# A change to a kernel

A Trainium2 kernel in raw Bass. Each change is traced through the code before it is run; then its result is given, and at the end why.

## The inputs

The reference program's inputs, by name, type and shape:

~~~text
x: float32 [625, 256]
src: int32 [20000]
dst: int32 [20000]
L0_gnn_W_l: float32 [256, 256]
L0_gnn_W_r: float32 [256, 256]
L0_gnn_b_r: float32 [256]
L0_mix_Wqkv: float32 [768, 256]
L0_mix_bqkv: float32 [768]
L0_mix_Wproj: float32 [256, 256]
L0_mix_bproj: float32 [256]
L0_mix_temperature: float32 [1, 8, 1, 1]
L0_ffn_W1: float32 [256, 1024]
L0_ffn_b1: float32 [1024]
L0_ffn_Wg: float32 [1024, 8]
L0_ffn_bg: float32 [8]
L0_ffn_Wd: float32 [8, 1024, 256]
L0_ffn_bd: float32 [8, 256]
~~~

## The kernel

This version passes the check below. Parts that the changes do not touch are left out, as marked.

~~~python
from contextlib import ExitStack
import concourse.bass as bass
from concourse import mybir
F32 = mybir.dt.float32
F16 = mybir.dt.float16
BF16 = mybir.dt.bfloat16
I32 = mybir.dt.int32
U32 = mybir.dt.uint32
ALU = mybir.AluOpType
ACT = mybir.ActivationFunctionType
AX = mybir.AxisListType
P = 128
LN_EPS = 1e-5
NORM_EPS = 1e-12
def gps_layer(nc, x, src, dst, w_qkv, b_qkv, w_lr, b_r, w_proj, b_proj, temp,
              w1, b1, wg, bg, wd, bd, rows_sorted, out):
    N, C = x.shape
    TP = 125
    T = N // TP
    KC = C // P
    NCH = src.shape[1]
    GC = 10
    NG = NCH // GC
    OHW = TP * (T - 1) + P
    H = temp.shape[1]
    D = C // H
    HG = P // D
    SC2 = float(D) ** 0.5
    SC = SC2 ** 0.5
    HID = w1.shape[2]
    KH = HID // P
    E = bg.shape[1]
    HALF = [(0, (N + 1) // 2), ((N + 1) // 2, N)]
    HW = HALF[0][1]
    BANK = 512
    SPLIT = [(0, BANK), (BANK, N)]
    assert N == T * TP and NG * GC == NCH and NG % 2 == 0 and H == 2 * HG
    with ExitStack() as ctx:
        def sb(name, shape, dt=F32):
            return ctx.enter_context(nc.sbuf_tensor(name, shape, dt))
        def sem(name):
            return ctx.enter_context(nc.semaphore(name))
        ps = ctx.enter_context(nc.psum_tensor("ps", [P, 8, BANK], F32))
        psf = ps[:, :, :].rearrange("p b n -> p (b n)")
        x_sb = sb("x_sb", [TP, T, C])
        src_i = sb("src_i", [TP, NCH], I32)
        dst_i = sb("dst_i", [TP, NCH], I32)
        wqkv_sb = sb("wqkv_sb", [P, KC, 3 * C])
        bqkv_sb = sb("bqkv_sb", [1, 3 * C])
        wlr_sb = sb("wlr_sb", [P, KC, 2 * C])
        wproj_sb = sb("wproj_sb", [P, KC, C])
        br_sb = sb("br_sb", [TP, C])
        bproj_sb = sb("bproj_sb", [TP, C])
        temp_sb = sb("temp_sb", [TP, H])
        w1_sb = sb("w1_sb", [P, KC, HID])
# ... lines 56 to 58 left out
        WD = E * KH * C
        OH = 2 * 2 * GC * OHW // 2
        BIG = 2 * KH * N
        LATE = -(-(OH - BIG) // (KH * C))
# ... lines 63 to 66 left out
        ident = sb("ident", [P, P])
        blk = sb("blk", [P, P])
        identh = sb("identh", [P, P], F16)
        node_ids = sb("node_ids", [TP, OHW], F16)
        ids_m1 = sb("ids_m1", [TP, OHW], F16)
        ones_c = sb("ones_c", [P, P])
# ... lines 73 to 77 left out
        src_f = sb("src_f", [TP, NCH])
        dst_f = sb("dst_f", [TP, NCH])
# ... lines 80 to 84 left out
        at_sb = sb("at_sb", [P, T * N])
        qk_sb = sb("qk_sb", [P, 2560])
        oh = mem[0:TP, WD + BIG - OH:WD + BIG].bitcast(BF16).rearrange("p (b w j n) -> p b w j n", b=2, w=2, j=GC)
# ... lines 88 to 93 left out
        RW = rows_sorted.shape[1]
        row = sb("row", [TP, T, RW])
        x2 = row[:, :, 0:C]
        x2n = row[:, :, C:2 * C]
        selp = row[:, :, 2 * C:2 * C + E]
        node = row[:, :, 2 * C + E]
        bn = sb("bn", [TP, T, 6])
        mv = sb("mv", [TP, T, 2])
        rstd = sb("rstd", [TP, T])
        xn = x2n
        xnT = sb("xnT", [P, KC, N])
        xb = sb("xb", [TP, T, C])
        qk = qk_sb[0:TP, :].rearrange("p (t c) -> p t c", t=T)
        sq = at_sb[0:TP, 0:T * 2 * C].rearrange("p (t c) -> p t c", t=T)
# ... lines 108 to 111 left out
        MA = sb("MA", [P, 2, P])
        ks = sb("ks", [P, 2])
        vs = sb("vs", [P, 2])
        NGB = 4
        g = qk_sb[0:TP, 0:NGB * 2 * HW].rearrange("p (b i n) -> p b i n", b=NGB, i=2)
        yT = sb("yT", [P, 2, N])
        uq = yT
        AT = at_sb[0:TP, :].rearrange("p (s n) -> p s n", s=T)
        cnt = sb("cnt", [TP, T])
        x2nT = xnT
        lg = sb("lg", [TP, T, E])
        mx = sb("mx", [TP, T])
        ex = sb("ex", [TP, T, E])
        se = sb("se", [TP, T])
# ... lines 126 to 131 left out
        pos_f = sb("pos_f", [TP, T])
# ... lines 133 to 141 left out
        in_bqkv = sem("in_bqkv")
# ... lines 143 to 149 left out
        pool_const = sem("pool_const")
# ... lines 151 to 153 left out
        flag_sum = sem("flag_sum")
        flags_ready = sem("flags_ready")
        oh_ready = sem("oh_ready")
        steps_ready = sem("steps_ready")
        half_ready = sem("half_ready")
        st_ps = sem("st_ps")
        A_left = sem("A_left")
        st_copied_a = sem("st_copied_a")
        st_copied_v = sem("st_copied_v")
        hl_ready = sem("hl_ready")
        oh_free = sem("oh_free")
        var_ready = sem("var_ready")
        std_ready = sem("std_ready")
        xn_ready = sem("xn_ready")
        xT_ps = sem("xT_ps")
        xT_ready = sem("xT_ready")
        qkv_ps = sem("qkv_ps")
        qkv_copied = sem("qkv_copied")
# ... lines 172 to 189 left out
        rp_ps = sem("rp_ps")
        x2_ready = sem("x2_ready")
# ... lines 192 to 200 left out
        rows_back = sem("rows_back")
        esum_ps = sem("esum_ps")
        eflags_ready = sem("eflags_ready")
        selT_ps = sem("selT_ps")
# ... lines 205 to 209 left out
        AW = TP + 1
        def a_block(s, t):
            return ps[:, s, AW * t:AW * (t + 1)] if t < 4 else ps[:, 5 + s // 4, AW * (s % 4):AW * (s % 4 + 1)]
        def count_parts():
            for s in range(T):
                yield tiles(AT[:, s, 0:4 * TP]), ps[0:TP, s, 0:4 * AW].rearrange("p (t n) -> p t n", n=AW)
            yield AT[:, 0:4, 4 * TP:N], ps[0:TP, 5, 0:4 * AW].rearrange("p (t n) -> p t n", n=AW)
            yield AT[:, 4, 4 * TP:N], ps[0:TP, 6, 0:AW]
        ACT_STEPS = (5, 6)
        def wide(b):
            return psf[:, BANK * b:BANK * b + T * P].rearrange("p (t n) -> p t n", n=P)[:, :, 0:TP]
        def wide_h(b):
            return ps[:, b, :].bitcast(F16)[:, 0:T * P].rearrange("p (t n) -> p t n", n=P)[:, :, 0:TP]
        ST_BANKS = (6, 7, 4, 5)
        def tiles(row):
            return row.rearrange("p (t n) -> p t n", n=TP)
        units = [(hg, hf, m, pr) for hg in range(2) for hf in range(2) for m in range(T) for pr in range(2)]
        SLOTS = 3
        block = ctx.enter_context(nc.Block())
        @block.sync
        def _(sp):
            sp.dma_start(src_i[:, :], src).then_inc(in_e, 16)
            sp.dma_start(dst_i[:, :], dst).then_inc(in_e, 16)
            sp.dma_start(wqkv_sb[:, :, :], w_qkv).then_inc(in_wqkv, 16)
            sp.dma_start(bqkv_sb[:, :], b_qkv).then_inc(in_bqkv, 16)
            sp.dma_start(wlr_sb[:, :, :], w_lr).then_inc(in_wlr, 16)
            sp.dma_start(br_sb[:, :], b_r.partition_broadcast(TP)).then_inc(in_bias, 16)
            sp.dma_start(bproj_sb[:, :], b_proj.partition_broadcast(TP)).then_inc(in_bias, 16)
            sp.dma_start(temp_sb[:, :], temp.partition_broadcast(TP)).then_inc(in_bias, 16)
            sp.dma_start(wproj_sb[:, :, :], w_proj).then_inc(in_wproj, 16)
            sp.dma_start(w1_sb[:, :, :], w1).then_inc(in_w1, 16)
            sp.dma_start(b1_sb[:, :], b1).then_inc(in_gate, 16)
            sp.dma_start(wg_sb[:, :, :], wg).then_inc(in_gate, 16)
            sp.dma_start(bg_sb[:, :], bg.partition_broadcast(TP)).then_inc(in_gate, 16)
            sp.dma_start(bd_sb[:, :], bd).then_inc(in_bd, 16)
            for e in range(E):
                if e == E - LATE:
                    sp.wait_ge(A_done, 1)
                sp.dma_start(wd_sb[:, e, :, :], wd[:, e, :, :]).then_inc(in_wd, 16)
            sp.wait_ge(rows_sent, 16 * T)
            sp.dma_start(row[:, :, :], rows_sorted.rearrange("(t p) c -> p t c", p=TP)).then_inc(rows_back, 16)
        @block.gpsimd
        def _(pool):
            made = [0]
            def step(ins):
                made[0] += 1
                ins.then_inc(pool_chain, 1)
                pool.wait_ge(pool_chain, made[0])
# ... lines 258 to 269 left out
            step(nc.gpsimd.tensor_copy(identh[:, :], ident[:, :]))
            nc.gpsimd.memset(zeros[:, :], 0.0).then_inc(pool_const, 1)
            step(nc.gpsimd.iota(erank[:, :], pattern=[[-1, E]], base=E, channel_multiplier=0,
                                allow_small_or_imprecise_dtypes=True))
# ... lines 274 to 280 left out
            step(nc.gpsimd.affine_select(out=tri[:, :], in_=tri[:, :], compare_op=ALU.is_gt, fill=0.0,
                                         base=0, pattern=[[1, TP]], channel_multiplier=-1))
            nc.gpsimd.memset(z[:, :, C:C + 1], 1.0).then_inc(pool_const, 1)
            pool.wait_ge(in_x, 16)
            pool.wait_ge(in_bias, 48)
# ... lines 286 to 289 left out
            nc.gpsimd.iota(node, pattern=[[TP, T]], base=0, channel_multiplier=1,
                           allow_small_or_imprecise_dtypes=True).then_inc(pool_const, 1)
            for t in range(T):
                pool.wait_ge(scales_ready, 1)
# ... lines 294 to 301 left out
                ins.then_inc(hl_ready, 1)
            pool.wait_ge(pool_const, 3)
            pool.wait_ge(pos_ready, 1)
            for t in range(T):
                nc.gpsimd.indirect_dma_start(rows_sorted, bass.IndirectOffsetOnAxis(pos[:, t:t + 1], 0),
                                             row[:, t, :], None).then_inc(rows_sent, 16)
            for t in range(T):
                pool.wait_ge(acc_ready, T * E + t + 1)
                nc.gpsimd.indirect_dma_start(out, bass.IndirectOffsetOnAxis(node_u[:, t:t + 1], 0),
                                             x2[:, t, :], None).then_inc(out_sent, 16)
            pool.wait_ge(out_sent, 16 * T)
        @block.scalar
        def _(act):
            act.dma_start(x_sb[:, :, :], x.rearrange("(t p) c -> p t c", p=TP)).then_inc(in_x, 16)
            act.wait_ge(var_ready, 1)
            nc.scalar.activation(rstd[:, :], rstd[:, :], ACT.Sqrt).then_inc(std_ready, 1)
            for c in range(KC):
                act.wait_ge(xT_ps, c + 1)
                nc.scalar.copy(tiles(xnT[:, c, :]), wide(2 * c)).then_inc(xT_ready, 1)
            for t in range(T):
                act.wait_ge(qkv_ps, t + 1)
                nc.scalar.copy(qk[:, t, :], ps[0:TP, 6 + t % 2, :])
                nc.scalar.activation(sq[:, t, :], ps[0:TP, 6 + t % 2, :], ACT.Square)
                nc.scalar.copy(v[:, t, :], ps[0:TP, 4 + t % 2, 0:C])
                if t == 0:
                    act.wait_ge(pool_const, 2)
                nc.scalar.copy(z[:, t, 0:C], ps[0:TP, 4 + t % 2, C:2 * C]).then_inc(qkv_copied, 1)
            act.wait_ge(half_ready, 1)
            def steps(first, last):
                with act.Fori(first, last) as i:
                    for b in range(2):
                        act.wait_ge(oh_free, 2 * i + b + 1)
                        for j in range(ACT_STEPS[b]):
                            col = i * (2 * GC) + (b * GC + j)
                            ins = nc.scalar.activation(oh[:, b, 1, j, :], ids_m1[:, :], ACT.Sign,
                                                       bias=half_dst[:, bass.ds(col, 1)])
                        ins.then_inc(steps_ready, 1)
            steps(0, 1)
            act.wait_ge(norm_sq, 1)
            nc.scalar.activation(nrm[:, 0, :, :], nrm[:, 0, :, :], ACT.Sqrt, scale=SC2)
            nc.scalar.activation(nrm[:, 1, :, :], nrm[:, 1, :, :], ACT.Sqrt).then_inc(norm_sd, 1)
            steps(1, NG // 2)
            act.wait_ge(A_done, 1)
            for counts, sums in count_parts():
                nc.scalar.copy(counts, sums[..., 0:TP]).then_inc(A_left, 1)
            for c in range(2):
                act.wait_ge(qkT_ps, c + 1)
                nc.scalar.copy(tiles(qT[:, c, :]), wide(2 * c)).then_inc(qkT_copied, 1)
            for n in range(0, 2 * H, 2):
                act.wait_ge(st_ps, n + 1)
                nc.scalar.copy(tiles(st[:, n % 2, n // 2, :]), wide_h(ST_BANKS[n % 4])).then_inc(st_copied_a, 1)
            for u, (hg, hf, m, pr) in enumerate(units):
                lo, hi = HALF[hf]
                w = hi - lo
                act.wait_ge(s_ps, u + 1)
                if u >= NGB:
                    act.wait_ge(g_used, (u - NGB) // 2 + 1)
                b = 2 * (u % SLOTS)
                nc.scalar.activation(g[:, u % NGB, :, 0:w], ps[0:TP, b:b + 2, 0:w], ACT.Square,
                                     bias=sc2_col[0:TP, :]).then_inc(g_ready, 1)
            act.wait_ge(var_ready, 2)
            nc.scalar.activation(rstd[:, :], rstd[:, :], ACT.Sqrt).then_inc(std_ready, 1)
            for c in range(KC):
                act.wait_ge(xT_ps, KC + c + 1)
                nc.scalar.copy(tiles(x2nT[:, c, :]), wide(2 * c)).then_inc(xT_ready, 1)
            act.wait_ge(in_gate, 48)
            def hidden(again):
                for k in range(KH):
                    act.wait_ge(f_ps, again * KH + k + 1)
                    nc.scalar.activation(hT[:, k, :], psf[:, 1024 * (k % 2):1024 * (k % 2) + N], ACT.Gelu,
                                         bias=b1_sb[:, k:k + 1]).then_inc(h_ready, 1)
            hidden(0)
            act.wait_ge(ex_in, 1)
            nc.scalar.activation(ex[:, :, :], lg[:, :, :], ACT.Exp).then_inc(ex_ready, 1)
            for c in range(KC):
                act.wait_ge(xT_ps, 2 * KC + c + 1)
                nc.scalar.copy(tiles(x2nT[:, c, :]), wide(2 * c)).then_inc(xT_ready, 1)
            hidden(1)
        @block.vector
        def _(dve):
            made = [0]
            def step(ins):
                made[0] += 1
                ins.then_inc(dve_chain, 1)
                dve.wait_ge(dve_chain, made[0])
# ... lines 387 to 389 left out
            step(nc.vector.tensor_copy(dst_f[:, :], dst_i[:, :]))
            nc.vector.tensor_scalar(half_dst[:, :], dst_f[:, :], -1.0, 0.5, ALU.mult, ALU.add).then_inc(half_ready, 1)
            dve.wait_ge(pool_chain, 3)
            step(nc.vector.tensor_tensor(ge, dst_f[:, None, :].broadcast_to([TP, T + 1, NCH]),
                                         thr[:, :, None].broadcast_to([TP, T + 1, NCH]), ALU.is_ge))
            step(nc.vector.tensor_tensor(inr, ge[:, 0:T, :], ge[:, 1:T + 1, :], ALU.subtract))
            nc.vector.tensor_reduce(in_tile[:, :, :], inr.rearrange("p k (g j) -> p k g j", j=GC),
                                    AX.X, ALU.add).then_inc(flag_rows, 1)
            dve.wait_ge(in_x, 16)
            for t in range(T):
                step(nc.vector.bn_stats(bn[:, t, :], x_sb[:, t, :]))
                step(nc.vector.bn_aggr(mv[:, t, :], bn[:, t, :]))
            nc.vector.tensor_scalar(rstd[:, :], mv[:, :, 1], LN_EPS, None, ALU.add).then_inc(var_ready, 1)
            dve.wait_ge(flag_sum, 1)
            dve.wait_ge(pool_chain, 3 + T)
# ... lines 405 to 410 left out
            nc.vector.tensor_copy(flags[:, :], flag_g[:, :]).then_inc(flags_ready, 1)
            dve.wait_ge(std_ready, 1)
            step(nc.vector.reciprocal(rstd[:, :], rstd[:, :]))
            for t in range(T):
                ins = nc.vector.tensor_scalar(xn[:, t, :], x_sb[:, t, :], mv[:, t, 0:1], rstd[:, t:t + 1],
                                              ALU.subtract, ALU.mult)
            ins.then_inc(xn_ready, 1)
            def fill(first, last):
                with dve.Fori(first, last) as i:
                    for b in range(2):
                        dve.wait_ge(oh_free, 2 * i + b + 1)
                        for j in range(GC):
                            col = i * (2 * GC) + (b * GC + j)
                            ins = nc.vector.tensor_scalar(oh[:, b, 0, j, :], node_ids[:, :],
                                                          src_f[:, bass.ds(col, 1)], None, ALU.is_equal)
                            if j >= ACT_STEPS[b]:
                                ins = nc.vector.tensor_scalar(oh[:, b, 1, j, :], ids_m1[:, :],
                                                              dst_f[:, bass.ds(col, 1)], 2.0, ALU.is_ge, ALU.mult)
                        ins.then_inc(oh_ready, 1)
            fill(0, 1)
            dve.wait_ge(qkv_copied, T)
            for w in range(2):
                ins = nc.vector.tensor_reduce(
                    nrm[:, w, :, :], sq[:, :, w * C:(w + 1) * C].rearrange("p t (h d) -> p t h d", d=D),
                    AX.X, ALU.add)
            ins.then_inc(norm_sq, 1)
            fill(1, 2)
# ... lines 438 to 441 left out
            nc.vector.scalar_tensor_tensor(nrm[:, 0, :, :], nrm[:, 0, :, :], SC2,
                                           temp_sb[:, None, :].broadcast_to([TP, T, H]), ALU.mult, ALU.mult)
            nc.vector.tensor_scalar(nrm[:, 1, :, :], nrm[:, 1, :, :], SC, None, ALU.mult).then_inc(scales_ready, 1)
            fill(2, NG // 2)
            for n, (counts, sums) in enumerate(count_parts()):
                dve.wait_ge(A_left, n + 1)
                nc.vector.tensor_tensor(counts, sums[..., 1:AW], counts, ALU.subtract).then_inc(A_copied, 1)
            dve.wait_ge(m_ps, 1)
            for hg in range(2):
# ... lines 451 to 455 left out
            for n in range(1, 2 * H, 2):
                dve.wait_ge(st_ps, n + 1)
                nc.vector.tensor_copy(tiles(st[:, n % 2, n // 2, :]), wide_h(ST_BANKS[n % 4])).then_inc(st_copied_v, 1)
            for hg in range(2):
                dve.wait_ge(u_ps, hg + 1)
# ... lines 461 to 463 left out
            for hg in range(2):
                dve.wait_ge(n_ps, hg + 1)
                nc.vector.tensor_scalar(rn[:, hg, :], psf[:, 1024 * hg:1024 * hg + N],
                                        2.0 * N * SC2 * SC2, None, ALU.add).then_inc(n_ready, 1)
            dve.wait_ge(n_ready, 2)
            for hg in range(2):
                step(nc.vector.reciprocal(rn[:, hg, :], rn[:, hg, :]))
            for k in range(4):
                hg, (lo, hi) = k // 2, HALF[k % 2]
                dve.wait_ge(g_used, T * (k + 1))
                nc.vector.scalar_tensor_tensor(yT[:, hg, lo:hi], ps[:, 6 + k % 2, 0:hi - lo], vs[:, hg:hg + 1],
                                               rn[:, hg, lo:hi], ALU.add, ALU.mult).then_inc(y_ready, 1)
            dve.wait_ge(xb_ready, 1)
            for t in range(T):
                dve.wait_ge(rp_ps, t + 1)
                a = ps[0:TP, 2 * (t % 2), :]
                r = ps[0:TP, 2 * (t % 2) + 1, :]
                step(nc.vector.tensor_scalar(cnt[:, t:t + 1], a[:, C:C + 1], 2.0, None, ALU.max))
                step(nc.vector.reciprocal(cnt[:, t:t + 1], cnt[:, t:t + 1]))
                step(nc.vector.scalar_tensor_tensor(x2[:, t, :], a[:, 0:C], cnt[:, t:t + 1], xb[:, t, :],
                                                    ALU.mult, ALU.add))
                nc.vector.tensor_tensor(x2[:, t, :], x2[:, t, :], r[:, 0:C], ALU.add).then_inc(x2_ready, 1)
                dve.wait_ge(x2_ready, t + 1)
                step(nc.vector.bn_stats(bn[:, t, :], x2[:, t, :]))
                step(nc.vector.bn_aggr(mv[:, t, :], bn[:, t, :]))
            nc.vector.tensor_scalar(rstd[:, :], mv[:, :, 1], LN_EPS, None, ALU.add).then_inc(var_ready, 1)
            dve.wait_ge(std_ready, 2)
            step(nc.vector.reciprocal(rstd[:, :], rstd[:, :]))
            for t in range(T):
                ins = nc.vector.tensor_scalar(x2n[:, t, :], x2[:, t, :], mv[:, t, 0:1], rstd[:, t:t + 1],
                                              ALU.subtract, ALU.mult)
            ins.then_inc(xn_ready, 1)
            dve.wait_ge(lg_ps, 1)
            dve.wait_ge(in_gate, 48)
            step(nc.vector.tensor_tensor(lg[:, :, :], ps[0:TP, 4, 0:T * E].rearrange("p (t e) -> p t e", e=E),
                                         bg_sb[:, None, :].broadcast_to([TP, T, E]), ALU.add))
            step(nc.vector.tensor_reduce(mx[:, :], lg[:, :, :], AX.X, ALU.max))
            mxb = mx[:, :, None].broadcast_to([TP, T, E])
            nc.vector.tensor_tensor(lg[:, :, :], lg[:, :, :], mxb, ALU.subtract).then_inc(ex_in, 1)
            dve.wait_ge(ex_in, 1)
            step(nc.vector.scalar_tensor_tensor(eq[:, :, :], lg[:, :, :], 0.0,
# ... lines 505 to 507 left out
            nc.vector.tensor_tensor(eq[:, :, :], eq[:, :, :], rk[:, :, None].broadcast_to([TP, T, E]),
                                    ALU.is_equal).then_inc(rank_in, 1)
            dve.wait_ge(rank_in, 1)
            dve.wait_ge(ex_ready, 1)
# ... lines 512 to 519 left out
            step(nc.vector.tensor_tensor(at_e[:, :, :], inc[:, :, :], tot[:, :, :], ALU.subtract))
            step(nc.vector.tensor_tensor(at_e[:, :, :], at_e[:, :, :], pre, ALU.add))
            step(nc.vector.tensor_tensor(at_e[:, :, :], at_e[:, :, :], eq[:, :, :].rearrange("p t e -> p e t"),
                                         ALU.mult))
            step(nc.vector.tensor_reduce(pos_f[:, :], at_e[:, :, :].rearrange("p e t -> p t e"), AX.X, ALU.add))
            nc.vector.tensor_copy(pos[:, :], pos_f[:, :]).then_inc(pos_ready, 1)
            dve.wait_ge(rows_back, 16)
            nc.vector.tensor_copy(node_u[:, :], node)
            dve.wait_ge(esum_ps, 1)
            step(nc.vector.tensor_scalar(eflag_f[:, :, :], ps[0:1, 4, 64:64 + T * E].rearrange(
                "p (t e) -> p t e", e=E), 0.0, None, ALU.is_gt))
            step(nc.vector.tensor_tensor(eflag_f[:, :, :], eflag_f[:, :, :],
                                         bits[:, :, None].broadcast_to([1, T, E]), ALU.mult))
            step(nc.vector.tensor_reduce(eflag_g[:, :], eflag_f[:, :, :].rearrange("p t e -> p e t"),
                                         AX.X, ALU.add))
            nc.vector.tensor_copy(eflags[:, :], eflag_g[:, :]).then_inc(eflags_ready, 1)
            dve.wait_ge(selT_ps, 1)
            nc.vector.tensor_copy(tiles(selT[:, :]), wide(5)[0:E]).then_inc(selT_ready, 1)
            for t in range(T):
                dve.wait_ge(bd_ps, t + 1)
                nc.vector.tensor_tensor(x2[:, t, :], x2[:, t, :], ps[0:TP, t, 0:C], ALU.add
                                        ).then_inc(acc_ready, 1)
            with dve.Fori(0, E) as e:
                for t in range(T):
                    dve.wait_ge(e_ps, e * T + (t + 1))
                    dve.wait_ge(acc_ready, e * T + (t + 1))
                    nc.vector.scalar_tensor_tensor(x2[:, t, :], ps[0:TP, t, 0:C],
                                                   row[:, t, bass.ds(e + 2 * C, 1)], x2[:, t, :],
                                                   ALU.mult, ALU.add).then_inc(acc_ready, 1)
        @block.tensor
        def _(pe):
            mm = nc.tensor.matmul
            pe.sem_inc(oh_free, 2)
            pe.wait_ge(pool_const, 1)
            pe.wait_ge(flag_rows, 1)
            mm(ps[0:1, 6, 0:T * NG], ones_c[0:TP, 0:1], in_tile[:, :, :].rearrange("p k g -> p (k g)"),
               start=True, stop=True).then_inc(flag_sum, 1)
            pe.wait_ge(xn_ready, 1)
            for c in range(KC):
                for t in range(T):
                    ins = nc.tensor.transpose(wide(2 * c)[:, t, :], xn[:, t, P * c:P * (c + 1)], ident[0:TP, 0:TP])
                ins.then_inc(xT_ps, 1)
            pe.wait_ge(in_wqkv, 16)
            pe.wait_ge(in_bqkv, 16)
            pe.wait_ge(in_wlr, 16)
            pe.wait_ge(xT_ready, KC)
            for t in range(T):
                if t >= 2:
                    pe.wait_ge(qkv_copied, t - 1)
                own = slice(TP * t, TP * (t + 1))
                for c in range(KC):
                    mm(ps[0:TP, 6 + t % 2, :], xnT[:, c, own], wqkv_sb[:, c, 0:2 * C], start=(c == 0), stop=False)
                mm(ps[0:TP, 6 + t % 2, :], ones_c[0:1, 0:TP], bqkv_sb[:, 0:2 * C], start=False, stop=True)
                b = 4 + t % 2
                for c in range(KC):
                    mm(ps[0:TP, b, 0:C], xnT[:, c, own], wqkv_sb[:, c, 2 * C:3 * C], start=(c == 0), stop=False)
                mm(ps[0:TP, b, 0:C], ones_c[0:1, 0:TP], bqkv_sb[:, 2 * C:3 * C], start=False, stop=True)
                for c in range(KC):
                    ins = mm(ps[0:TP, b, C:2 * C], xnT[:, c, own], wlr_sb[:, c, 0:C], start=(c == 0),
                             stop=(c == KC - 1))
                ins.then_inc(qkv_ps, 1)
            pe.wait_ge(qkv_copied, T)
            pe.wait_ge(flags_ready, 1)
            for b in range(7):
                mm(ps[:, b, :], zeros[:, 0:P], zeros[:, :], start=True, stop=False, skip_group_check=True)
            with pe.Fori(0, NG // 2) as i:
                for b in range(2):
                    has = pe.value_load(flags[0:1, bass.ds(i * 2 + b, 1)])
                    pe.wait_ge(oh_ready, 2 * i + b + 1)
                    pe.wait_ge(steps_ready, 2 * i + b + 1)
                    for t in range(T):
# ... lines 591 to 596 left out
                    mm(ps[:, 6, 256:384], zeros[:, 0:P], zeros[:, 0:P], start=False, stop=False,
                       skip_group_check=True).then_inc(oh_free, 1)
            for b in range(7):
                ins = mm(ps[:, b, 0:2], zeros[:, 0:P], zeros[:, 0:2], start=False, stop=True, skip_group_check=True)
            ins.then_inc(A_done, 1)
            pe.wait_ge(hl_ready, T)
            for c in range(2):
# ... lines 604 to 606 left out
                ins.then_inc(qkT_ps, 1)
            pe.wait_ge(pool_const, 2)
            pe.wait_ge(A_copied, T + 2)
            for hg in range(2):
# ... lines 611 to 647 left out
            def scores(u):
                hg, hf, m, pr = units[u]
                lo, hi = HALF[hf]
                if u >= SLOTS:
                    pe.wait_ge(g_ready, u - SLOTS + 1)
                for i in range(2):
                    h = HG * hg + 2 * pr + i
                    ins = mm(ps[0:TP, 2 * (u % SLOTS) + i, 0:hi - lo], st[:, 1, h, TP * m:TP * (m + 1)],
                             st[:, 0, h, lo:hi], start=True, stop=True)
                ins.then_inc(s_ps, 1)
# ... lines 658 to 683 left out
            for t in range(T):
                if t >= 2:
                    pe.wait_ge(x2_ready, t - 1)
                own = slice(TP * t, TP * (t + 1))
                b = 2 * (t % 2)
                for s in range(T):
                    mm(ps[0:TP, b, 0:C + 1], AT[:, s, own], z[:, s, :], start=(s == 0), stop=(s == T - 1))
                for c in range(KC):
                    mm(ps[0:TP, b + 1, 0:C], xnT[:, c, own], wlr_sb[:, c, C:2 * C], start=(c == 0), stop=False)
                for c in range(KC):
                    ins = mm(ps[0:TP, b + 1, 0:C], yT[:, c, own], wproj_sb[:, c, :], start=False,
                             stop=(c == KC - 1))
                ins.then_inc(rp_ps, 1)
            def hidden(again):
                for c in range(KC):
                    for t in range(T):
                        ins = nc.tensor.transpose(wide(2 * c)[:, t, :], x2n[:, t, P * c:P * (c + 1)],
                                                  ident[0:TP, 0:TP])
                    ins.then_inc(xT_ps, 1)
                if again:
                    selp2 = row[:, :, 2 * C:2 * C + E]
                    for t in range(T):
                        ins = mm(ps[0:1, 4, 64 + E * t:64 + E * (t + 1)], ones_c[0:TP, 0:1], selp2[:, t, :],
                                 start=True, stop=True)
                    ins.then_inc(esum_ps, 1)
                    for t in range(T):
                        ins = nc.tensor.transpose(wide(5)[0:E, t, :], selp2[:, t, :], ident[0:TP, 0:TP])
                    ins.then_inc(selT_ps, 1)
                pe.wait_ge(xT_ready, (2 + again) * KC)
                for k in range(KH):
                    if k >= 2:
                        pe.wait_ge(h_ready, again * KH + k - 1)
                    for lo, hi in SPLIT:
                        for c in range(KC):
                            ins = mm(psf[:, 1024 * (k % 2) + lo:1024 * (k % 2) + hi],
                                     w1_sb[:, c, P * k:P * (k + 1)], x2nT[:, c, lo:hi],
                                     start=(c == 0), stop=(c == KC - 1))
                    ins.then_inc(f_ps, 1)
            pe.wait_ge(xn_ready, 2)
            pe.wait_ge(in_w1, 16)
            hidden(0)
            pe.wait_ge(in_gate, 48)
            pe.wait_ge(h_ready, KH)
            for t in range(T):
                for k in range(KH):
                    ins = mm(ps[0:TP, 4, E * t:E * (t + 1)], hT[:, k, TP * t:TP * (t + 1)], wg_sb[:, k, :],
                             start=(k == 0), stop=(k == KH - 1))
            ins.then_inc(lg_ps, 1)
            pe.wait_ge(rank_in, 1)
            sel = eq[:, :, :].rearrange("p t e -> p (t e)")
            mm(ps[0:TP, 5, 0:T * E], tri[:, :], sel, start=True, stop=True)
            mm(ps[0:TP, 6, 0:T * E], ones_c[0:TP, 0:TP], sel, start=True, stop=True).then_inc(rank_ps, 1)
            pe.wait_ge(rows_back, 16)
            hidden(1)
            pe.wait_ge(h_ready, 2 * KH)
            pe.wait_ge(selT_ready, 1)
            pe.wait_ge(in_bd, 16)
            for t in range(T):
                mm(ps[0:TP, t, 0:C], selT[:, TP * t:TP * (t + 1)], bd_sb[:, :],
                   start=True, stop=True).then_inc(bd_ps, 1)
            pe.wait_ge(in_wd, 16 * E)
            pe.wait_ge(eflags_ready, 1)
            with pe.Fori(0, E) as e:
                has = pe.value_load(eflags[0:1, bass.ds(e, 1)])
                for t in range(T):
# ... lines 749 to 754 left out
                    with pe.Else():
                        mm(ps[0:TP, t, 0:C], zeros[:, 0:TP], zeros[:, 0:C], start=True, stop=True).then_inc(e_ps, 1)
_OUT = (625, 256)
def kernel(**inputs):
# ... lines 759 to 761 left out
    a = {k: np.asarray(v) for k, v in inputs.items()}
    def rows(w, k):
        return np.ascontiguousarray(w.reshape(k, 128, -1).transpose(1, 0, 2))
    tp = 125
# ... lines 766 to 784 left out
    args = [nc.dram_tensor(f"in_{n}", v.shape, mybir.dt.from_np(v.dtype), kind="ExternalInput").ap()
            for n, v in arrays.items()]
    out = nc.dram_tensor("out_0", _OUT, F32, kind="ExternalOutput").ap()
    rows_sorted = nc.dram_tensor("rows_sorted", (625, 521), F32, kind="Internal").ap()
# ... lines 789 to 792 left out
~~~

## The check

Each version is built for the chip and then run in the instruction-level simulator with its race detector on. The run must end, and the outputs must be finite and agree with the reference within bounds. A version can fail by a data race, a semaphore race, a deadlock, NaN or inf, wrong values, a read of memory that it has not written, or a refusal by the build. The simulator fills memory that was never written with NaN and refuses most reads of bytes that still belong to an earlier tile.

## Change 1, to the kernel above

~~~diff
--- before.py
+++ after.py
@@ -46,7 +46,7 @@
         src_i = sb("src_i", [TP, NCH], I32)
         dst_i = sb("dst_i", [TP, NCH], I32)
         wqkv_sb = sb("wqkv_sb", [P, KC, 3 * C])
-        bqkv_sb = sb("bqkv_sb", [1, 3 * C])
+        bqkv_sb = sb("bqkv_sb", [TP, 3 * C])
         wlr_sb = sb("wlr_sb", [P, KC, 2 * C])
         wproj_sb = sb("wproj_sb", [P, KC, C])
         br_sb = sb("br_sb", [TP, C])
@@ -116,6 +116,9 @@
         g = qk_sb[0:TP, 0:NGB * 2 * HW].rearrange("p (b i n) -> p b i n", b=NGB, i=2)
         yT = sb("yT", [P, 2, N])
         uq = yT
+        PW = N + N % 2
+        perm = at_sb[0:TP, 0:T * PW // 2].bitcast(BF16).rearrange("p (t n) -> p t n", t=T)
+        xs = qk_sb[0:TP, 0:3 * T * C // 2].bitcast(BF16).rearrange("p (i t c) -> p i t c", i=3, t=T)
         AT = at_sb[0:TP, :].rearrange("p (s n) -> p s n", s=T)
         cnt = sb("cnt", [TP, T])
         x2nT = xnT
@@ -157,6 +160,15 @@
         steps_ready = sem("steps_ready")
         half_ready = sem("half_ready")
         st_ps = sem("st_ps")
+        z_copied = sem("z_copied")
+        sq_ready = sem("sq_ready")
+        var2_ready = sem("var2_ready")
+        std2_ready = sem("std2_ready")
+        xn2_ready = sem("xn2_ready")
+        x2T_ps = sem("x2T_ps")
+        x2T_ready = sem("x2T_ready")
+        xs_ready = sem("xs_ready")
+        perm_ready = sem("perm_ready")
         A_left = sem("A_left")
         st_copied_a = sem("st_copied_a")
         st_copied_v = sem("st_copied_v")
@@ -220,6 +232,8 @@
             return psf[:, BANK * b:BANK * b + T * P].rearrange("p (t n) -> p t n", n=P)[:, :, 0:TP]
         def wide_h(b):
             return ps[:, b, :].bitcast(F16)[:, 0:T * P].rearrange("p (t n) -> p t n", n=P)[:, :, 0:TP]
+        def x2T_bank(t):
+            return psf[:, 4 * BANK:].rearrange("p (c n) -> p c n", c=KC)[:, :, P * t:P * t + TP]
         ST_BANKS = (6, 7, 4, 5)
         def tiles(row):
             return row.rearrange("p (t n) -> p t n", n=TP)
@@ -231,7 +245,7 @@
             sp.dma_start(src_i[:, :], src).then_inc(in_e, 16)
             sp.dma_start(dst_i[:, :], dst).then_inc(in_e, 16)
             sp.dma_start(wqkv_sb[:, :, :], w_qkv).then_inc(in_wqkv, 16)
-            sp.dma_start(bqkv_sb[:, :], b_qkv).then_inc(in_bqkv, 16)
+            sp.dma_start(bqkv_sb[:, :], b_qkv.partition_broadcast(TP)).then_inc(in_bqkv, 16)
             sp.dma_start(wlr_sb[:, :, :], w_lr).then_inc(in_wlr, 16)
             sp.dma_start(br_sb[:, :], b_r.partition_broadcast(TP)).then_inc(in_bias, 16)
             sp.dma_start(bproj_sb[:, :], b_proj.partition_broadcast(TP)).then_inc(in_bias, 16)
@@ -318,14 +332,12 @@
             for c in range(KC):
                 act.wait_ge(xT_ps, c + 1)
                 nc.scalar.copy(tiles(xnT[:, c, :]), wide(2 * c)).then_inc(xT_ready, 1)
+            act.wait_ge(pool_const, 2)
             for t in range(T):
                 act.wait_ge(qkv_ps, t + 1)
-                nc.scalar.copy(qk[:, t, :], ps[0:TP, 6 + t % 2, :])
-                nc.scalar.activation(sq[:, t, :], ps[0:TP, 6 + t % 2, :], ACT.Square)
-                nc.scalar.copy(v[:, t, :], ps[0:TP, 4 + t % 2, 0:C])
-                if t == 0:
-                    act.wait_ge(pool_const, 2)
-                nc.scalar.copy(z[:, t, 0:C], ps[0:TP, 4 + t % 2, C:2 * C]).then_inc(qkv_copied, 1)
+                nc.scalar.copy(z[:, t, 0:C], ps[0:TP, 4 + t % 2, C:2 * C]).then_inc(z_copied, 1)
+                act.wait_ge(qkv_copied, t + 1)
+                nc.scalar.activation(sq[:, t, :], qk[:, t, :], ACT.Square).then_inc(sq_ready, 1)
             act.wait_ge(half_ready, 1)
             def steps(first, last):
                 with act.Fori(first, last) as i:
@@ -359,11 +371,12 @@
                 b = 2 * (u % SLOTS)
                 nc.scalar.activation(g[:, u % NGB, :, 0:w], ps[0:TP, b:b + 2, 0:w], ACT.Square,
                                      bias=sc2_col[0:TP, :]).then_inc(g_ready, 1)
-            act.wait_ge(var_ready, 2)
-            nc.scalar.activation(rstd[:, :], rstd[:, :], ACT.Sqrt).then_inc(std_ready, 1)
-            for c in range(KC):
-                act.wait_ge(xT_ps, KC + c + 1)
-                nc.scalar.copy(tiles(x2nT[:, c, :]), wide(2 * c)).then_inc(xT_ready, 1)
+            for t in range(T):
+                act.wait_ge(var2_ready, t + 1)
+                nc.scalar.activation(rstd[:, t:t + 1], rstd[:, t:t + 1], ACT.Sqrt).then_inc(std2_ready, 1)
+            for t in range(T):
+                act.wait_ge(x2T_ps, t + 1)
+                nc.scalar.copy(x2nT[:, :, TP * t:TP * (t + 1)], x2T_bank(t)).then_inc(x2T_ready, 1)
             act.wait_ge(in_gate, 48)
             def hidden(again):
                 for k in range(KH):
@@ -374,8 +387,8 @@
             act.wait_ge(ex_in, 1)
             nc.scalar.activation(ex[:, :, :], lg[:, :, :], ACT.Exp).then_inc(ex_ready, 1)
             for c in range(KC):
-                act.wait_ge(xT_ps, 2 * KC + c + 1)
-                nc.scalar.copy(tiles(x2nT[:, c, :]), wide(2 * c)).then_inc(xT_ready, 1)
+                act.wait_ge(xT_ps, KC + c + 1)
+                nc.scalar.copy(x2nT[:, c, :], psf[:, 1024 * c:1024 * c + N]).then_inc(xT_ready, 1)
             hidden(1)
         @block.vector
         def _(dve):
@@ -415,20 +428,31 @@
                 ins = nc.vector.tensor_scalar(xn[:, t, :], x_sb[:, t, :], mv[:, t, 0:1], rstd[:, t:t + 1],
                                               ALU.subtract, ALU.mult)
             ins.then_inc(xn_ready, 1)
+            def fill_chunk(b, j, col):
+                ins = nc.vector.tensor_scalar(oh[:, b, 0, j, :], node_ids[:, :], src_f[:, bass.ds(col, 1)], None,
+                                              ALU.is_equal)
+                if j >= ACT_STEPS[b]:
+                    ins = nc.vector.tensor_scalar(oh[:, b, 1, j, :], ids_m1[:, :], dst_f[:, bass.ds(col, 1)], 2.0,
+                                                  ALU.is_ge, ALU.mult)
+                if j == GC - 1:
+                    ins.then_inc(oh_ready, 1)
             def fill(first, last):
                 with dve.Fori(first, last) as i:
                     for b in range(2):
                         dve.wait_ge(oh_free, 2 * i + b + 1)
                         for j in range(GC):
-                            col = i * (2 * GC) + (b * GC + j)
-                            ins = nc.vector.tensor_scalar(oh[:, b, 0, j, :], node_ids[:, :],
-                                                          src_f[:, bass.ds(col, 1)], None, ALU.is_equal)
-                            if j >= ACT_STEPS[b]:
-                                ins = nc.vector.tensor_scalar(oh[:, b, 1, j, :], ids_m1[:, :],
-                                                              dst_f[:, bass.ds(col, 1)], 2.0, ALU.is_ge, ALU.mult)
-                        ins.then_inc(oh_ready, 1)
-            fill(0, 1)
-            dve.wait_ge(qkv_copied, T)
+                            fill_chunk(b, j, i * (2 * GC) + (b * GC + j))
+            dve.wait_ge(in_bqkv, 16)
+            dve.wait_ge(oh_free, 2)
+            for t in range(T):
+                dve.wait_ge(qkv_ps, t + 1)
+                nc.vector.tensor_tensor(qk[:, t, :], ps[0:TP, 6 + t % 2, :], bqkv_sb[:, 0:2 * C], ALU.add)
+                dve.wait_ge(z_copied, t + 1)
+                nc.vector.tensor_tensor(v[:, t, :], ps[0:TP, 4 + t % 2, 0:C], bqkv_sb[:, 2 * C:3 * C], ALU.add
+                                        ).then_inc(qkv_copied, 1)
+                for n in range(2 * GC * t // T, 2 * GC * (t + 1) // T):
+                    fill_chunk(n // GC, n % GC, n)
+            dve.wait_ge(sq_ready, T)
             for w in range(2):
                 ins = nc.vector.tensor_reduce(
                     nrm[:, w, :, :], sq[:, :, w * C:(w + 1) * C].rearrange("p t (h d) -> p t h d", d=D),
@@ -474,25 +498,32 @@
                 nc.vector.scalar_tensor_tensor(yT[:, hg, lo:hi], ps[:, 6 + k % 2, 0:hi - lo], vs[:, hg:hg + 1],
                                                rn[:, hg, lo:hi], ALU.add, ALU.mult).then_inc(y_ready, 1)
             dve.wait_ge(xb_ready, 1)
-            for t in range(T):
-                dve.wait_ge(rp_ps, t + 1)
-                a = ps[0:TP, 2 * (t % 2), :]
-                r = ps[0:TP, 2 * (t % 2) + 1, :]
-                step(nc.vector.tensor_scalar(cnt[:, t:t + 1], a[:, C:C + 1], 2.0, None, ALU.max))
-                step(nc.vector.reciprocal(cnt[:, t:t + 1], cnt[:, t:t + 1]))
-                step(nc.vector.scalar_tensor_tensor(x2[:, t, :], a[:, 0:C], cnt[:, t:t + 1], xb[:, t, :],
-                                                    ALU.mult, ALU.add))
-                nc.vector.tensor_tensor(x2[:, t, :], x2[:, t, :], r[:, 0:C], ALU.add).then_inc(x2_ready, 1)
-                dve.wait_ge(x2_ready, t + 1)
-                step(nc.vector.bn_stats(bn[:, t, :], x2[:, t, :]))
-                step(nc.vector.bn_aggr(mv[:, t, :], bn[:, t, :]))
-            nc.vector.tensor_scalar(rstd[:, :], mv[:, :, 1], LN_EPS, None, ALU.add).then_inc(var_ready, 1)
-            dve.wait_ge(std_ready, 2)
-            step(nc.vector.reciprocal(rstd[:, :], rstd[:, :]))
-            for t in range(T):
-                ins = nc.vector.tensor_scalar(x2n[:, t, :], x2[:, t, :], mv[:, t, 0:1], rstd[:, t:t + 1],
-                                              ALU.subtract, ALU.mult)
-            ins.then_inc(xn_ready, 1)
+            for t in range(T + 1):
+                if t < T:
+                    dve.wait_ge(rp_ps, t + 1)
+                    a = ps[0:TP, 2 * (t % 2), :]
+                    rest = ps[0:TP, 2 * (t % 2) + 1, :]
+                    step(nc.vector.tensor_scalar(cnt[:, t:t + 1], a[:, C:C + 1], 2.0, None, ALU.max))
+                    step(nc.vector.reciprocal(cnt[:, t:t + 1], cnt[:, t:t + 1]))
+                    step(nc.vector.scalar_tensor_tensor(x2[:, t, :], a[:, 0:C], cnt[:, t:t + 1], xb[:, t, :],
+                                                        ALU.mult, ALU.add))
+                    nc.vector.tensor_tensor(x2[:, t, :], x2[:, t, :], rest[:, 0:C], ALU.add).then_inc(x2_ready, 1)
+                    dve.wait_ge(x2_ready, t + 1)
+                    step(nc.vector.bn_stats(bn[:, t, :], x2[:, t, :]))
+                    step(nc.vector.bn_aggr(mv[:, t, :], bn[:, t, :]))
+                    nc.vector.tensor_scalar(rstd[:, t:t + 1], mv[:, t, 1:2], LN_EPS, None, ALU.add
+                                            ).then_inc(var2_ready, 1)
+                if t >= 1:
+                    dve.wait_ge(std2_ready, t)
+                    step(nc.vector.reciprocal(rstd[:, t - 1:t], rstd[:, t - 1:t]))
+                    nc.vector.tensor_scalar(x2n[:, t - 1, :], x2[:, t - 1, :], mv[:, t - 1, 0:1], rstd[:, t - 1:t],
+                                            ALU.subtract, ALU.mult).then_inc(xn2_ready, 1)
+            dve.wait_ge(xn2_ready, T)
+            step(nc.vector.tensor_copy(xs[:, 0], x2n))
+            step(nc.vector.tensor_tensor(v[:, :, :], x2n, xs[:, 0], ALU.subtract))
+            step(nc.vector.tensor_copy(xs[:, 1], v[:, :, :]))
+            step(nc.vector.tensor_tensor(v[:, :, :], v[:, :, :], xs[:, 1], ALU.subtract))
+            nc.vector.tensor_copy(xs[:, 2], v[:, :, :]).then_inc(xs_ready, 1)
             dve.wait_ge(lg_ps, 1)
             dve.wait_ge(in_gate, 48)
             step(nc.vector.tensor_tensor(lg[:, :, :], ps[0:TP, 4, 0:T * E].rearrange("p (t e) -> p t e", e=E),
@@ -523,6 +554,9 @@
                                          ALU.mult))
             step(nc.vector.tensor_reduce(pos_f[:, :], at_e[:, :, :].rearrange("p e t -> p t e"), AX.X, ALU.add))
             nc.vector.tensor_copy(pos[:, :], pos_f[:, :]).then_inc(pos_ready, 1)
+            for t in range(T):
+                nc.vector.tensor_scalar(perm[:, t, :], node_ids[:, 0:PW], pos_f[:, t:t + 1], None, ALU.is_equal
+                                        ).then_inc(perm_ready, 1)
             dve.wait_ge(rows_back, 16)
             nc.vector.tensor_copy(node_u[:, :], node)
             dve.wait_ge(esum_ps, 1)
@@ -560,25 +594,21 @@
                     ins = nc.tensor.transpose(wide(2 * c)[:, t, :], xn[:, t, P * c:P * (c + 1)], ident[0:TP, 0:TP])
                 ins.then_inc(xT_ps, 1)
             pe.wait_ge(in_wqkv, 16)
-            pe.wait_ge(in_bqkv, 16)
             pe.wait_ge(in_wlr, 16)
             pe.wait_ge(xT_ready, KC)
             for t in range(T):
                 if t >= 2:
                     pe.wait_ge(qkv_copied, t - 1)
+                    pe.wait_ge(z_copied, t - 1)
                 own = slice(TP * t, TP * (t + 1))
-                for c in range(KC):
-                    mm(ps[0:TP, 6 + t % 2, :], xnT[:, c, own], wqkv_sb[:, c, 0:2 * C], start=(c == 0), stop=False)
-                mm(ps[0:TP, 6 + t % 2, :], ones_c[0:1, 0:TP], bqkv_sb[:, 0:2 * C], start=False, stop=True)
-                b = 4 + t % 2
-                for c in range(KC):
-                    mm(ps[0:TP, b, 0:C], xnT[:, c, own], wqkv_sb[:, c, 2 * C:3 * C], start=(c == 0), stop=False)
-                mm(ps[0:TP, b, 0:C], ones_c[0:1, 0:TP], bqkv_sb[:, 2 * C:3 * C], start=False, stop=True)
-                for c in range(KC):
-                    ins = mm(ps[0:TP, b, C:2 * C], xnT[:, c, own], wlr_sb[:, c, 0:C], start=(c == 0),
-                             stop=(c == KC - 1))
+                for lo, hi, b, w in ((0, 2 * C, 6 + t % 2, wqkv_sb[:, :, 0:2 * C]),
+                                     (0, C, 4 + t % 2, wqkv_sb[:, :, 2 * C:3 * C]),
+                                     (C, 2 * C, 4 + t % 2, wlr_sb[:, :, 0:C])):
+                    for c in range(KC):
+                        ins = mm(ps[0:TP, b, lo:hi], xnT[:, c, own], w[:, c, :], start=(c == 0), stop=(c == KC - 1))
                 ins.then_inc(qkv_ps, 1)
             pe.wait_ge(qkv_copied, T)
+            pe.wait_ge(z_copied, T)
             pe.wait_ge(flags_ready, 1)
             for b in range(7):
                 mm(ps[:, b, :], zeros[:, 0:P], zeros[:, :], start=True, stop=False, skip_group_check=True)
@@ -694,33 +724,32 @@
                     ins = mm(ps[0:TP, b + 1, 0:C], yT[:, c, own], wproj_sb[:, c, :], start=False,
                              stop=(c == KC - 1))
                 ins.then_inc(rp_ps, 1)
+            for t in range(T):
+                pe.wait_ge(xn2_ready, t + 1)
+                for c in range(KC):
+                    ins = nc.tensor.transpose(x2T_bank(t)[:, c], x2n[:, t, P * c:P * (c + 1)], ident[0:TP, 0:TP])
+                ins.then_inc(x2T_ps, 1)
             def hidden(again):
-                for c in range(KC):
-                    for t in range(T):
-                        ins = nc.tensor.transpose(wide(2 * c)[:, t, :], x2n[:, t, P * c:P * (c + 1)],
-                                                  ident[0:TP, 0:TP])
-                    ins.then_inc(xT_ps, 1)
-                if again:
-                    selp2 = row[:, :, 2 * C:2 * C + E]
-                    for t in range(T):
-                        ins = mm(ps[0:1, 4, 64 + E * t:64 + E * (t + 1)], ones_c[0:TP, 0:1], selp2[:, t, :],
-                                 start=True, stop=True)
-                    ins.then_inc(esum_ps, 1)
-                    for t in range(T):
-                        ins = nc.tensor.transpose(wide(5)[0:E, t, :], selp2[:, t, :], ident[0:TP, 0:TP])
-                    ins.then_inc(selT_ps, 1)
-                pe.wait_ge(xT_ready, (2 + again) * KC)
                 for k in range(KH):
                     if k >= 2:
                         pe.wait_ge(h_ready, again * KH + k - 1)
+                    if again and k == KH // 2:
+                        pe.wait_ge(rows_back, 16)
+                        for t in range(T):
+                            ins = mm(ps[0:1, 4, 64 + E * t:64 + E * (t + 1)], ones_c[0:TP, 0:1], selp[:, t, :],
+                                     start=True, stop=True)
+                        ins.then_inc(esum_ps, 1)
+                        for t in range(T):
+                            ins = nc.tensor.transpose(wide(5)[0:E, t, :], selp[:, t, :], ident[0:TP, 0:TP])
+                        ins.then_inc(selT_ps, 1)
                     for lo, hi in SPLIT:
                         for c in range(KC):
                             ins = mm(psf[:, 1024 * (k % 2) + lo:1024 * (k % 2) + hi],
                                      w1_sb[:, c, P * k:P * (k + 1)], x2nT[:, c, lo:hi],
                                      start=(c == 0), stop=(c == KC - 1))
                     ins.then_inc(f_ps, 1)
-            pe.wait_ge(xn_ready, 2)
             pe.wait_ge(in_w1, 16)
+            pe.wait_ge(x2T_ready, T)
             hidden(0)
             pe.wait_ge(in_gate, 48)
             pe.wait_ge(h_ready, KH)
@@ -733,7 +762,15 @@
             sel = eq[:, :, :].rearrange("p t e -> p (t e)")
             mm(ps[0:TP, 5, 0:T * E], tri[:, :], sel, start=True, stop=True)
             mm(ps[0:TP, 6, 0:T * E], ones_c[0:TP, 0:TP], sel, start=True, stop=True).then_inc(rank_ps, 1)
-            pe.wait_ge(rows_back, 16)
+            pe.wait_ge(xs_ready, 1)
+            pe.wait_ge(perm_ready, T)
+            for c in range(KC):
+                for lo, hi in SPLIT:
+                    for n in range(3 * T):
+                        ins = mm(psf[:, 1024 * c + lo:1024 * c + hi], xs[:, n // T, n % T, P * c:P * (c + 1)],
+                                 perm[:, n % T, lo:hi], start=(n == 0), stop=(n == 3 * T - 1))
+                ins.then_inc(xT_ps, 1)
+            pe.wait_ge(xT_ready, 2 * KC)
             hidden(1)
             pe.wait_ge(h_ready, 2 * KH)
             pe.wait_ge(selT_ready, 1)
~~~

### Trace

1. Hunks in order.
   - `bqkv_sb` becomes [TP, 3*C], loaded with `partition_broadcast`.
   - New views: `perm` on `at_sb`, `xs` on `qk_sb`.
   - Nine new semaphores.
   - `x2T_bank(t)` names a view of banks 4-7.
   - ACT: the QKV copies shrink to `z` and `sq`; the second-norm square root goes per column; `x2T_bank(t)` is copied per tile; one copy per `c` comes from `psf[:, 1024*c...]`.
   - DVE: bias adds out of PSUM with 20 fill chunks woven in, a pipelined second norm, a three-part BF16 split into `xs`, and the `perm` writes.
   - PE: no bias matmuls, a `z_copied` wait, per-tile transposes, a moved gate block in `hidden`, and permutation matmuls.

2. Sizes. `out` is (625, 256), so N=625, C=256, T=5, KC=2. PW=626. `perm` uses 5*626/2=1565 of 3125 columns and `xs` uses 3*5*256/2=1920 of 2560. `node_ids` has OHW=628 columns, so `0:PW` fits. `bqkv_sb` reserves 3072 bytes on every partition in either shape. Does the broadcast accept `b_qkv`, if it is a [1, 3C] array? `temp` is two-dimensional (`temp.shape[1]`) and takes the same call into [TP, H], so that form builds.

3. QKV, t=0. PE raises `qkv_ps` to 1. ACT copies `z` from bank 4 while DVE reads bank 6. DVE then has `dve.wait_ge(z_copied, t + 1)` before it touches bank 4, so ACT and DVE never share it. ACT squares `qk` in SBUF after `qkv_copied` 1. At t=2 PE reuses banks 6 and 4 after `qkv_copied` 1 and `z_copied` 1. At t=4 it needs 3 of each. The final waits for T precede the zero matmuls over banks 0-6. Each add has one PSUM input, and `in_bqkv` is awaited on DVE. No cycle: each t needs only earlier work.

4. Woven fill. Tile t covers n=4t..4t+3, so n=0..19 once each. `j == GC - 1` occurs at n=9 (t=2) and n=19 (t=4), giving `oh_ready` 2 as before. Both values of `ACT_STEPS` are below 9, so the increment sits on the chunk's last instruction. `oh_free` is already 2 from `pe.sem_inc(oh_free, 2)`. The removed `fill(0, 1)` took its waits for 1 and 2 with it, and `dve.wait_ge(oh_free, 2)` covers both.

5. Second norm. At t=0 DVE writes `rstd[:, 0:1]` and raises `var2_ready` to 1. ACT takes the root and `std2_ready` becomes 1. At t=1 DVE finishes column 1's variance, then waits `std2_ready` 1 and normalises tile 0. At t=4 it sets `var2_ready` 5, waits `std2_ready` 4 and writes tile 3, raising `xn2_ready` to 4. At t=5 it waits for 5 and writes tile 4. Different columns are touched concurrently, never the same bytes. PE's rp loop at t=4 needs `x2_ready` 3, which DVE reaches without any transpose, so nothing blocks.

6. Banks of the new transposes. `psf[:, 4 * BANK:]` is 2048 columns split into two runs of 1024. For c=0, tiles 0-3 start at 0, 128, 256 and 384, all in bank 4, and tile 4 starts at 512, in bank 5. For c=1 they lie in bank 6 and bank 7. Four tiles therefore share banks 4 and 6 on the same partitions.

7. Is ACT's read of tile t kept apart from PE's write of a later tile in that bank? PE: `pe.wait_ge(xn2_ready, t + 1)`, two transposes, `x2T_ps`. It has no wait on `x2T_ready` until `pe.wait_ge(x2T_ready, T)` after the loop. ACT: five roots first, then `act.wait_ge(x2T_ps, t + 1)` and a copy of both banks. The roots delay the first copy until `var2_ready` is 5. Does that delay order it after tile 3's transpose? PE's tile 3 needs `xn2_ready` 4, which DVE produces only after it has itself posted `var2_ready` 5, with a reciprocal and a 256-column `tensor_scalar` in between.

8. The two branches after `var2_ready` 5 run side by side.
   - ACT does one [TP, 1] square root, finds `x2T_ps` at least 1 once tile 0 is transposed, and reads banks 4 and 6 for tile 0, then 1, then 2. The `x2T_ps` values 1 to 3 do not depend on tile 3.
   - DVE does the reciprocal and `x2n[:, 3, :]`, and PE then writes columns 384..508 of bank 4 and the same of bank 6.

   No semaphore leads from ACT's copy of tile 0, 1 or 2 to PE's transpose of tile 3, nor back. The bytes differ, yet the bank and the 32-partition quadrants are the same. The Trainium skill's PSUM page states that a TensorE write and a ScalarE read on one bank and quadrant collide even at disjoint columns, and that guarding must go by bank and quadrant, not address. Each ACT copy moves 250 elements per partition, so three of them span well over the time DVE needs for its two small operations. Overlap is likely as well as permitted. Tile 4 lies in banks 5 and 7 and does not join in.

9. Is `x2nT` (that is, `xnT`) overwritten too early? PE issues the transposes after every rp matmul, and matmuls complete in program order, so `x2T_ps` 1 implies those reads ended. Banks 0-3 for `hidden(0)` follow `x2T_ready` 5, which implies that DVE's rp reads are over.

10. `xs` and `perm`. DVE has passed `g_used` 20 and `rp_ps` 5 before writing either, so the `g` and `AT` readers are done. The split is x2n, the residual, and the residual of that: three BF16 parts, about 24 bits. Each chained write passes through `step`. `perm` has a one at column `pos_f`, so 15 matmuls (n=0..14) place each row at its sorted position, as the scatter did. Both operands are BF16, and outputs are 512 and 113 columns, one bank each. ACT waits `xT_ps` 3 and 4; `xT_ready` reaches 4 = 2*KC. Copy c=0 reads banks 0-1 while PE writes 2-3. Who last used `v` lies partly in lines left out; its printed uses are ordered.

11. Gate block. `rows_back` is awaited at k=KH//2 before `selp` is read. Banks 4, 5 and 6 were last read by DVE for logits and ranks, ahead of `pos_ready`, hence ahead of `rows_back`. The row reload cannot overtake the readers of `x2n`, since it follows `pos_ready`, which follows `lg_ps` and the xs split.

12. Weighing. QKV, the fill, the norm, the split and the permutation all close by named waits. The open place is `x2T_bank`: ACT copies tiles 0-2 from banks 4 and 6 with nothing ordering them against PE's transpose of tile 3 into those banks. Counts are satisfiable and values would be right on a lucky timing, so no deadlock or wrong number comes first. The forecast is a PSUM bank conflict reported as a data race.

Verdict before the run: it fails with a data race (chance of passing: 12 in 100).

### Result

The version failed with a data race.

~~~text
PsumBankConflict: PSUM bank conflict (core 0): Activation READ(ps) and the earlier PE WRITE(ps) both use PSUM bank 4, partitions 0-31, and nothing orders them: the earlier instruction is PE instruction #1529 and engine Activation is only synchronized with PE instructions through #1526.
Prior Instruction I-2400 :  PE Matmult wait:S[xn2_ready]>=3 out=[dt.float32@ps_set+2304:[[4096, 128], [1, 125]]] in=[dt.float32@ident_set:[[128, 125], [1, 125]], dt.float32@row_set+1298:[[2605, 125], [1, 128]]] start_tensor_calc=True stop_tensor_calc=True is_transpose=True tile_size=(128, 128) tile_position=(0, 0) 
Current Instruction I-518 : ACT TensorCopy wait:S[x2T_ps]>=1 out=[dt.float32@xnT_set:[[1250, 128], [625, 2], [1, 125]]] in=[dt.float32@ps_set+2048:[[4096, 128], [1024, 2], [1, 125]]]  update:S[x2T_ready]++1
~~~

## Trying a fix

Step 8 found this fault. The message catches tile 2 instead of tile 3: `ps_set+2304` is bank 4, column 256, PE #1529, while Activation, synchronized through #1526 by `x2T_ps` 1, reads tile 0 from 2048. Tiles of which ACT copies one while PE may still be writing another need separate banks, and bank reuse needs a wait.

~~~diff
--- before.py
+++ after.py
@@ -234,5 +234,5 @@
             return ps[:, b, :].bitcast(F16)[:, 0:T * P].rearrange("p (t n) -> p t n", n=P)[:, :, 0:TP]
         def x2T_bank(t):
-            return psf[:, 4 * BANK:].rearrange("p (c n) -> p c n", c=KC)[:, :, P * t:P * t + TP]
+            return ps[:, 4 + t % 4, 0:KC * P].rearrange("p (c n) -> p c n", n=P)[:, :, 0:TP]
         ST_BANKS = (6, 7, 4, 5)
         def tiles(row):
@@ -727,4 +727,6 @@
             for t in range(T):
                 pe.wait_ge(xn2_ready, t + 1)
+                if t >= 4:
+                    pe.wait_ge(x2T_ready, t - 3)
                 for c in range(KC):
                     ins = nc.tensor.transpose(x2T_bank(t)[:, c], x2n[:, t, P * c:P * (c + 1)], ident[0:TP, 0:TP])
~~~

Tiles 0 to 3 now take banks 4 to 7, both `c` blocks of a tile in one bank, 256 columns. Tile 4 returns to bank 4 only after `x2T_ready` 1, which ACT posts after reading tile 0; that copy needs only `x2T_ps` 1 and the five roots, so no cycle arises. Banks 5 and 7 are written earlier than before, but their score and `yT` readers likely finished before the rp matmuls. A fault hidden by this one remains the main risk. Chance of passing: 86 in 100.

The patched version passed the check.

The patch cures the fault: the run confirms both hunks together, though neither alone, and the patched version was not run on a chip. Given up is tile 4's freedom to be transposed before tile 0's copy ends. `act.wait_ge(x2T_ps, T)` before the copies would also order them, at the cost of all overlap between the copies and the transposes, so separate banks are one way and not the only one. The forecast's "likely finished" on banks 5 and 7 rests, for the score readers, on left-out lines; DVE's program order covers the `yT` reads.

## Why change 1 failed

The deciding rule, in the Trainium skill's PSUM page, is to guard by bank and quadrant, even for disjoint columns. Before the change, each `c` had its own banks (`wide(2 * c)`), and `ins.then_inc(xT_ps, 1)` came after all T transposes into them.

On a chip (not run) any real overlap would raise `PSUM_COLLISION`, and the PSUM page says colliding reads mostly return wrong data. Whether it overlaps depends on timing.

The trace in hindsight. The forecast before the first run was right. Steps 6 to 8 decided it, and they hold on the shared banks, the missing wait in the PE loop and the collision rule. Steps 8 and 12 pursued only tile 3's transpose. On DVE `xn2_ready` 3 precedes `var2_ready` 5, but no semaphore tells ACT, when it copies tile 0, that PE has finished tiles 1 and 2, so those writes are open as well. The claim in step 8 that overlap is likely was a timing guess, not measured. Step 10 on `v`, and step 11 on who last read banks 5 and 6, rested partly on left-out lines. The patched version's pass agrees with the closures elsewhere, in the simulator.

To carry over. When per-tile PSUM transposes replace whole-row ones and the consumer copies per tile, compute each tile's bank and check that semaphores order every copy against every later tile's write into the same bank and quadrant, in either order, disjoint columns included.
